# A change to a kernel

A Trainium2 kernel in raw Bass. Each change is traced through the code before it is run; then its result is given, and at the end why.

## The inputs

From the reference program:

~~~python
kernel_name = 'mk_adaln_d1_jaxref_r4_b8a0bd'
~~~

The reference program's inputs, by name, type and shape:

~~~text
L0_attn_hidden_states: float32 [32, 512, 256]
L0_attn_Wq: float32 [256, 256]
L0_attn_bq: float32 [256]
L0_attn_Wk: float32 [256, 256]
L0_attn_bk: float32 [256]
L0_attn_Wv: float32 [256, 256]
L0_attn_bv: float32 [256]
L0_attn_Wo: float32 [256, 256]
L0_attn_bo: float32 [256]
L0_attn_rel_bias: float32 [32, 16]
L0_ffn_w_gate: float32 [704, 256]
L0_ffn_w_up: float32 [704, 256]
L0_ffn_w_down: float32 [256, 704]
L0_c: float32 [32, 256]
L0_wmod: float32 [256, 1536]
~~~

## The kernel

This version passes the check below. Parts that the changes do not touch are left out, as marked.

~~~python
from contextlib import ExitStack
from functools import lru_cache
import numpy as np
import concourse.bass as bass
from concourse import mybir
F32 = mybir.dt.float32
F32R = mybir.dt.float32r
BF16 = mybir.dt.bfloat16
F16 = mybir.dt.float16
I32 = mybir.dt.int32
ALU = mybir.AluOpType
ACT = mybir.ActivationFunctionType
AX = mybir.AxisListType
P = 128
B, S, D = 32, 512, 256
H, HD = 16, 16
FF = 704
NT = S // P
DT = D // P
FT = -(-FF // P)
FR = FF - (FT - 1) * P
BLK = 16
BUCKETS, MAX_DIST = 32, 64
HALF = 64
# ... lines 25 to 36 left out
RING_S, RING_M = 2, 3
G4 = 4
C_ID, C_JLO, C_JHI, C_J2, C_IND, C_E, C_S0, C_S31, C_M = 0, 128, 256, 384, 512, 1024, 1536, 1664, 1792
C_W = C_M + 2 * NU + 4
def bucket_of(d):
    rp = max(d, 0)
# ... lines 43 to 52 left out
        for part in range(2):
# ... lines 54 to 57 left out
    for part in range(3):
# ... lines 59 to 72 left out
class Steps:
    def __init__(self, sem, names):
        self.sem, self.names = sem, names.split()
    def value(self, unit, name):
        return unit * len(self.names) + (self.names.index(name) + 1)
# ... lines 78 to 81 left out
def wait(eng, sem, value):
    if not (isinstance(value, int) and value <= 0):
        eng.wait_ge(sem, value)
def after(eng, steps, unit, name):
    wait(eng, steps.sem, steps.value(unit, name))
# ... lines 87 to 93 left out
JOBS = job_table()
# ... lines 95 to 118 left out
class Iteration:
# ... lines 120 to 129 left out
    def has_tile(self, s, lag):
        return self.steady or 0 <= NT * (self.n - 1) + s // 4 - 1 - lag < B * NT
    def tile(self, s, lag):
        return self.n * NT + (s // 4 - 1 - lag - NT)
    def half(self, shift):
# ... lines 135 to 137 left out
    def job(self, s, kind):
        at = [(t, k) for t, _, k in JOBS].index((s, kind))
# ... lines 140 to 144 left out
    def two_before(self, s, kind):
        at = [(t, k) for t, _, k in JOBS].index((s, kind))
# ... lines 147 to 149 left out
        past = [(m, t, k) for m in range(self.n - 2, self.n + 1) for i, (t, _, k) in enumerate(JOBS)
                if (m < self.n or i < at) and m >= FIRST and has_job(k, m, t)]
# ... lines 152 to 160 left out
def build(nc, x, wq, wk, wv, wo, bq, bk, bv, bo, rel, wg, wu, wd, c_t, wmod, cst, rows_dram, band_dram, parts_dram, out):
    with ExitStack() as ctx:
        def sb(name, shape, dt=F32):
            return ctx.enter_context(nc.sbuf_tensor(name, shape, dt))
        def sem(name):
# ... lines 166 to 172 stand in the diff
        values = sb("values", [P, 2, NT, H * VW + 32 - VW])
# ... lines 174 to 180 stand in the diff
        mod_col = sb("mod_col", [P, 4])
        band_t = sb("band_t", [P, H, P], F16)
        band_m = sb("band_m", [P, H, 3 * HALF], F16)
# ... lines 184 to 190 stand in the diff
        v_bias = sb("v_bias", [P, D])
        neg_half, eps = sb("neg_half", [P, NT]), sb("eps", [P, NT])
        wait_pad = sb("wait_pad", [P, 1])
# ... lines 194 to 203 stand in the diff
        xq_h, xq_l = sb("xq_h", [P, DT, P], F32R), sb("xq_l", [P, DT, P], F32R)
        tanh = sb("tanh", [P, 2, CHUNK])
# ... lines 206 to 212 stand in the diff
        ps_o = ctx.enter_context(nc.psum_tensor("ps_o", [P, S], F32))
        ps_x = ctx.enter_context(nc.psum_tensor("ps_x", [P, 2, S], F32))
        loaded, loaded2 = sem("weights_loaded"), sem("rows_loaded")
        setup_stored = sem("setup_stored")
        su_pe, su_act, su_dve, su_pool = sem("setup_pe"), sem("setup_act"), sem("setup_dve"), sem("setup_pool")
        x_loaded = sem("x_loaded")
        xres_loaded = [sem(f"xres_loaded_{t}") for t in range(NT)]
# ... lines 220 to 222 left out
        max_placed = [sem("max_placed_0"), sem("max_placed_1")]
        stored = [sem(f"stored_{t}") for t in range(NT)]
        scores_ready, exp_done, pv_done = sem("scores_ready"), sem("exp_done"), sem("pv_done")
# ... lines 226 to 228 left out
        a_dve = Steps(sem("a_dve"), "st0 st1 st2 st3 ag0 ag1 ag2 ag3 xh0 xh1 xh2 xh3")
        a_pool = Steps(sem("a_pool"), "eps rstd col")
        a_act = Steps(sem("a_act"), "h0a h0b h1a h1b p0 hi0 p1 hi1 p2 hi2 p3 hi3")
        mid_act = Steps(sem("mid_act"), "mid")
        rest_pool, low_pool = Steps(sem("rest_pool"), "rest"), Steps(sem("low_pool"), "low")
        v_dve = Steps(sem("v_dve"), "v0 v1")
        m_act = Steps(sem("m_act"), "rows")
        o_dve = Steps(sem("o_dve"), "recip ctx")
        f1_act = Steps(sem("f1_act"), "ctxT")
        f1_dve = Steps(sem("f1_dve"), "ctxl ga res st ag xh amax scale inv exp magic add sub")
        f1_pool = Steps(sem("f1_pool"), "xplus eps rstd mul add xn q")
# ... lines 240 to 246 stand in the diff
            if kind in TILEWISE:
# ... lines 248 to 254 stand in the diff
            if kind[0] == "x":
                return a_act, b, ("h0b", "h1b")[int(kind[2])]
            if kind[0] == "p":
# ... lines 258 to 260 left out
            if kind[0] == "m":
                return m_act, 2 * b + int(kind[1]), "rows"
            return o_dve, 4 * b + (s // 4 + 3) % 4, "ctx"
        raw = k_rows[0][:].rearrange("p h s -> p (h s)").bitcast(F32)
# ... lines 265 to 271 stand in the diff
        rel_sb = csb[0:BUCKETS, 2304:2304 + H]
        bo_sb = csb[0:B, 2560:2560 + D]
        mod = proj[:].rearrange("p a s -> p (a s)")[0:B, :]
        mod2 = x_in[:].rearrange("p t d -> p (t d)")[0:B, :]
        mrow = context[:].rearrange("p a t d -> p (a t d)")[0:B, 0:5 * D].rearrange("p (a d) -> p a d", a=5)
        mtmp = context[:].rearrange("p a t d -> p (a t d)")[0:B, 5 * D:8 * D].rearrange("p (a d) -> p a d", a=3)
# ... lines 278 to 284 stand in the diff
            "p (h u) -> p h u", h=H) for i in range(5)]
# ... lines 286 to 291 stand in the diff
            width = FF - n0
            return w[:, kt, 2 * n0 + op * width:2 * n0 + (op + 1) * width].rearrange("p (c n) -> p c n", c=1)
        def from_bank(job, w):
            return setup_a[:, job % 3, 0:w].rearrange("p (c n) -> p c n", c=2 if w > CHUNK else 1)
        x_v = x.rearrange("b (t p) d -> p b t d", p=P)
# ... lines 297 to 300 left out
        def _(sp):
            def load(dst, src):
                sp.dma_start(dst, src).then_inc(loaded, 16)
# ... lines 304 to 313 left out
            sp.wait_ge(su_pool, 1)
            for i, w in enumerate((wg, wu)):
                at = i * FT * D
# ... lines 317 to 320 left out
            sp.wait_ge(su_dve, SD["mrow"])
            sp.dma_start(rows_dram, mrow).then_inc(setup_stored, 16)
            sp.wait_ge(su_act, SA["band"])
            sp.dma_start(band_dram, band_sb).then_inc(setup_stored, 16)
            sp.wait_ge(setup_stored, 32)
            sp.wait_ge(su_pe, SP_["wT"])
            vec = band_dram
            for half in range(2):
                sp.dma_start(hank1[HALF * half:HALF * (half + 1)],
                             bass.AP(vec.tensor, vec.offset, [[1, HALF], [S, H], [1, P]])).then_inc(loaded2, 16)
            sp.dma_start(hank2, bass.AP(vec.tensor, vec.offset + 3 * HALF,
                                        [[1, P], [S, H], [1, 3 * HALF]])).then_inc(loaded2, 16)
            sp.wait_ge(su_dve, SD["end"])
            sp.wait_ge(su_act, SA["end"])
            def load_x(b):
                after(sp, a_act, b - 1, "h1b")
                sp.dma_start(x_in[:], x_v[:, bass.ds(b, 1), :, :].rearrange("p b t d -> p (b t) d")).then_inc(x_loaded, 16)
# ... lines 338 to 342 left out
            def replicate(it, half):
                wait(sp, scores_ready, 64 * it.n + 32 * (half + 1))
                for op, dst in ((0, q_rows[it.par]), (1, k_rows[it.par])):
                    wait(sp, parts_stored[2 * half + op], 16 * (it.n + 3))
                    src = parts_dram[it.par, half, op].rearrange("(h d) c n -> c d h n", d=HD)
                    for term, part in enumerate((TERMS_Q, TERMS_K)[op]):
                        sp.dma_start(dst[16 * term:16 * term + 16, 8 * half:8 * half + 8, :],
                                     src[part]).then_inc(replicated[half], 16)
            def emit(whole):
                it = whole
                n, par = it.n, it.par
                for s in range(16):
                    it = whole.fresh(sp, s)
                    n = it.n
                    if s in (10, 14) and it.has(2):
                        for p in ((0, 1) if s == 10 else (2, 3)):
                            after(sp, low_pool, 4 * (n + 2) + p, "low")
                            wait(sp, replicated[p // 2], 16 * N_REP * (n + 1))
                            sp.dma_start(parts_dram[par, p // 2, p % 2], parts[:, p % 2]).then_inc(parts_stored[p], 16)
                    if s == 11 and it.has(2):
                        replicate(it, 0)
                    if s == 0 and it.has(2):
                        load_x(n + 2)
                    if s == 12 and it.has(0):
# ... lines 367 to 374 stand in the diff
                        shift = 1 - half
                        if it.has(shift):
# ... lines 377 to 383 stand in the diff
                        sp.dma_start(out_v[:, bass.ds(it.tile(s, 2), 1), :].rearrange("p b d -> p (b d)"),
                                     x_mid[:, tt, :]).then_inc(stored[tt], 16)
                if it.has(2):
                    replicate(it, 1)
            iterations(sp, emit)
            for done in stored:
                sp.wait_ge(done, 16 * B)
        @block.tensor
        def _(pe):
            mm, tr = nc.tensor.matmul, nc.tensor.transpose
            pe.wait_ge(loaded, N_LOAD)
            pe.wait_ge(su_dve, SD["silu"])
            for n in range(3):
                for t in range(DT):
# ... lines 398 to 402 left out
            mm(setup_b[:, 1, H:2 * H], csb[0:BUCKETS, C_S31:C_S31 + P], rel_sb, start=True, stop=True).then_inc(su_pe, 1)
            pe.wait_ge(su_act, SA["ident"])
            pe.wait_ge(su_dve, SD["mrow"])
# ... lines 406 to 410 left out
            job = 0
            for op in range(2):
                for kt in range(DT):
                    for nts in (range(4), range(4, FT)):
                        if job >= 3:
                            pe.wait_ge(su_act, SA["w"] + job - 2)
                            pe.wait_ge(su_dve, SD["lo"] + job - 2)
                        for k, nt in enumerate(nts):
                            at = (op * FT + nt) * D + kt * P
                            m = tr(setup_a[:, job % 3, k * P:(k + 1) * P], raw[:, at:at + P], ident[:])
                        m.then_inc(su_pe, 1)
                        job += 1
# ... lines 423 to 429 stand in the diff
                m.then_inc(su_pe, 1)
                job += 1
            pe.wait_ge(su_dve, SD["end"])
            pe.wait_ge(su_act, SA["end"])
            pe.wait_ge(su_pool, SO["end"])
            def scores(it, s, j):
                h, kb = G4 * (s // 4) + j, s % 4
                at = 4 * s + j
                bank = at % RING_S
                if s % 8 == 0 and j == 0:
                    wait(pe, max_placed[s // 8], 16 * (it.n + 1))
                wait(pe, exp_done, it.n * 64 + ring_freed(at, RING_S))
                qr, kr = q_rows[it.par], k_rows[it.par]
                k0 = kb * P
# ... lines 444 to 448 left out
            def maxima(it, s, j):
# ... lines 450 to 454 left out
                if h % 8 == 0 and j == 0:
                    wait(pe, replicated[h // 8], 16 * N_REP * (b + 1))
                wait(pe, max_done, b * 64 + ring_freed(4 * h + j, RING_M))
                mm(ps_m[:, bank, :], q_rows[par][0:ROW_MAX, h, j * P:(j + 1) * P], k_rows[par][0:ROW_MAX, h, :],
                   start=True, stop=False)
                k0, c0 = (0, HALF) if j == 0 else (j * P - HALF, 0)
                mm(ps_m[:, bank, k0:j * P + P], rev[:, 2, :], band_m[:, h, c0:], start=False,
                   stop=True).then_inc(mscores_ready, 1)
            def weigh(it, s):
# ... lines 464 to 468 left out
                g, kb = u // 4, u % 4
                wait(pe, exp_done, prev * 64 + 4 * (u + 1))
                if u == 0:
                    after(pe, v_dve, prev, "v1")
                if kb == 0:
                    wait(pe, sum_copied, prev * 4 + g)
# ... lines 475 to 486 stand in the diff
                    return
                number, bank = it.job(s, kind)
                before = it.two_before(s, kind)
# ... lines 490 to 493 left out
                tile = it.tile(s, {"ctxT": 0, "wo": 0, "hT0": 2, "hT1": 2, "down": 2}.get(kind, 1))
                t = (s // 4 + 7 - {"ctxT": 0, "wo": 0, "hT0": 2, "hT1": 2, "down": 2}.get(kind, 1)) % NT
                if kind in ("xT0", "xT1"):
                    half = int(kind[2])
                    after(pe, a_dve, n + 2, f"xh{2 * half + 1}")
                    for k in range(2):
                        for dt in range(DT):
                            m = tr(ps[:, (k * DT + dt) * P:(k * DT + dt + 1) * P],
                                   x_in[:, 2 * half + k, dt * P:(dt + 1) * P], ident[:])
                elif kind[0] == "p":
                    p = int(kind[1])
                    w, half = (w_q, w_k)[p % 2], p // 2
# ... lines 506 to 516 left out
                elif kind in ("m0", "m1"):
                    half = int(kind[1])
                    shift = 1 - half
                    wait(pe, max_done, (n + shift) * 64 + 32 * (half + 1))
                    m = tr(ps[0:32, 0:P], neg_max[:, (par + shift) % 2, 32 * half:32 * half + 32], ident[:])
                elif kind == "oT":
                    g = (s // 4 + 3) % 4
                    wait(pe, sum_copied, (n if s >= 4 else n - 1) * 4 + g + 1)
                    for k in range(NT):
                        m = tr(ps[:, k * P:(k + 1) * P], o_t[:, k * P:(k + 1) * P], ident[:])
                elif kind == "ctxT":
# ... lines 528 to 530 left out
                    for dt in range(DT):
                        m = tr(ps[:, dt * P:(dt + 1) * P], context[:, bpar, t, dt * P:(dt + 1) * P], ident[:])
                elif kind == "wo":
                    after(pe, f1_dve, tile, "ctxl")
                    m = product(ps[:, 0:D], (ctx_h, ctx_l), (w_o_h, w_o_l))
                elif kind == "xqT":
                    after(pe, f1_pool, tile, "q")
                    for dt in range(DT):
                        m = tr(ps[:, dt * P:(dt + 1) * P], ffn_in[:, dt * P:(dt + 1) * P], ident[:])
# ... lines 540 to 546 stand in the diff
                        m = tr(ps[:, k * P:(k + 1) * P], hidden[:, t % 2, k * P:(k + 1) * P], ident[:])
                elif kind == "hT1":
                    after(pe, f3_pool, tile, "q")
# ... lines 550 to 559 stand in the diff
                for s in range(16):
                    it = whole.fresh(pe, s)
                    n = it.n
                    for j in range(4):
# ... lines 564 to 568 left out
                        for slot, pos, kind in JOBS:
                            if (slot, pos) == (s, j):
                                job(it, s, kind)
            iterations(pe, emit)
        @block.scalar
        def _(act):
            A = nc.scalar.activation
            act.wait_ge(loaded, N_LOAD)
            A(c_th, c_sb, ACT.Tanh, scale=0.5).then_inc(su_act, 1)
            A(ident[:], csb[:, C_ID:C_ID + P], ACT.Copy).then_inc(su_act, 1)
            act.wait_ge(su_pe, SP_["mod"])
            A(mod[:, 0:2 * S], setup_a[0:B, 0:2, :].rearrange("p a s -> p (a s)"), ACT.Copy).then_inc(su_act, 1)
            A(mod2[:, 0:S], setup_a[0:B, 2, :], ACT.Copy).then_inc(su_act, 1)
            act.wait_ge(su_pe, SP_["rel"])
            A(band_sb, setup_b[0:H, 0, :], ACT.Copy).then_inc(su_act, 1)
            A(c031, setup_b[:, 1, 0:2 * H], ACT.Copy).then_inc(su_act, 1)
            act.wait_ge(su_pe, SP_["modT"])
            A(mod_cols[:].rearrange("p b c -> p c b"), ps_x[:, 0, 0:4 * B].rearrange("p (c b) -> p c b", c=4),
              ACT.Copy).then_inc(su_act, 1)
            job = 0
            for op in range(2):
                for kt in range(DT):
                    for n0, w in ((0, 4 * P), (4 * P, FF - 4 * P)):
                        act.wait_ge(su_pe, SP_["modT"] + job + 1)
                        A(gate_up(w_gu_h, kt, op, n0), from_bank(job, w), ACT.Copy).then_inc(su_act, 1)
                        job += 1
# ... lines 595 to 601 stand in the diff
            def read_job(it, s, kind):
                number, bank = it.job(s, kind)
                act.wait_ge(job_ready, number + 1)
                return ps_x[:, bank, :]
            def emit(whole):
                it = whole
                n, par = it.n, it.par
                for s in range(16):
# ... lines 610 to 612 left out
                    for j in range(4):
                        if it.has(0):
                            e = n * 64 + (4 * s + j)
# ... lines 616 to 622 stand in the diff
                            if it.steady or 0 <= ob < B:
                                wait(act, pv_done, ob * 16 + 4 * (og + 1))
                                after(act, o_dve, ob * 4 + og - 1, "ctx")
                                A(o_t[:], ps_o[:], ACT.Copy).then_inc(sum_copied, 1)
                        if (s, j) in MID_AT and it.has(2):
                            p = MID_AT.index((s, j))
                            after(act, rest_pool, 4 * (n + 2) + p, "rest")
                            A(parts[:, p % 2, 1, :], proj[:, p % 2, :], ACT.Copy).then_inc(mid_act.sem, 1)
                        for slot, pos, kind in JOBS:
                            if (slot, pos) != (s, j) or not it.has_job(s, kind):
                                continue
                            if kind in ("xT0", "xT1"):
                                half = int(kind[2])
                                ps = read_job(it, s, kind)
# ... lines 637 to 639 left out
                                src = ps.rearrange("p (k t q) -> p k t q", k=2, t=DT)
                                for dt in range(DT):
                                    i = A(h_t[:, dt, 2 * half * P:(2 * half + 2) * P].rearrange("p (k q) -> p k q", k=2),
                                          src[:, :, dt, :], ACT.Identity, scale=mod_col[:, dt:dt + 1],
                                          bias=mod_col[:, 2 + dt:3 + dt]).then_inc(a_act.sem, 1)
                            elif kind[0] == "p":
                                p = int(kind[1])
                                ps = read_job(it, s, kind)
                                after(act, low_pool, 4 * (n + 2) + p - 2, "low")
                                wait(act, parts_stored[(p + 2) % 4], 16 * (n + 2 + p // 2))
                                for o in (proj[:, p % 2, :], parts[:, p % 2, 0, :]):
                                    A(o, ps, ACT.Identity, scale=1.0 if p % 2 else 0.25,
                                      bias=(b_q, b_k)[p % 2][:, p // 2:p // 2 + 1]).then_inc(a_act.sem, 1)
                            elif kind in ("m0", "m1"):
# ... lines 654 to 661 stand in the diff
                                i = A(ctx_h[:].rearrange("p a q -> p (a q)"), ps[:, 0:D], ACT.Copy).then_inc(f1_act.sem, 1)
                            elif kind == "xqT":
                                ps = read_job(it, s, kind)
                                after(act, f2_dve, it.tile(s, 2), "h2")
                                i = A(xq_h[:].rearrange("p a q -> p (a q)"), ps[:, 0:D], ACT.Copy).then_inc(f2_act.sem, 1)
                            elif kind[0] == "g":
                                c = int(kind[1])
                                ps = read_job(it, s, kind)
                                if c == 0:
                                    after(act, f2_dve, it.tile(s, 2), "h2")
                                if c == 2:
                                    after(act, f2_dve, it.tile(s, 1), "h0")
                                w = CHUNKS[c][1]
                                A(tanh[:, c % 2, 0:w], ps[:, 0:w], ACT.Tanh, scale=0.5).then_inc(f2_act.sem, 1)
# ... lines 676 to 686 stand in the diff
            v = nc.vector
            done = [0]
            def step(instr):
                done[0] += 1
                instr.then_inc(su_dve, 1)
                dve.wait_ge(su_dve, done[0])
            def mark(name):
                assert SD[name] == done[0], (name, done[0])
            dve.wait_ge(loaded, N_LOAD)
            dve.wait_ge(su_act, 1)
            step(v.scalar_tensor_tensor(c_th, c_th, 1.0, c_sb, ALU.add, ALU.mult))
            step(v.tensor_scalar(c_th, c_th, 0.5, None, ALU.mult))
            mark("silu")
            step(v.tensor_scalar(b_q[:], b_q[:], 0.25, None, ALU.mult))
            dve.wait_ge(su_act, SA["mod"])
# ... lines 702 to 732 left out
            dve.wait_ge(su_act, SA["rel"])
# ... lines 734 to 745 left out
            step(v.tensor_scalar(kc[3][CR], kcb[CR, 0], sel[0], sel[3], ALU.mult, ALU.add))
            step(v.scalar_tensor_tensor(kc[3][CR], kcb[CR, 1], sel[1], kc[3][CR], ALU.mult, ALU.add))
            step(v.scalar_tensor_tensor(kc[3][CR], kc[2][CR], sel[2], kc[3][CR], ALU.mult, ALU.add))
            ind = csb[CR, C_IND:C_IND + S]
            step(v.tensor_copy(x_in[CR].rearrange("p t d -> p (t d)")[:, 0:S], ind))
            ind = x_in[CR].rearrange("p t d -> p (t d)")[:, 0:S]
            step(v.tensor_copy(w_o_h[:], w_o_raw))
            step(v.tensor_tensor(w_o_l[:], w_o_raw, w_o_h[:].bitcast(F32), ALU.subtract))
            mark("lo")
            job = 0
            for op in range(2):
                for kt in range(DT):
                    for n0, w in ((0, 4 * P), (4 * P, FF - 4 * P)):
                        dve.wait_ge(su_act, SA["w"] + job + 1)
# ... lines 760 to 765 stand in the diff
            step(v.tensor_tensor(band_t[HALF:P], hank1[HALF:P], band_t[HALF:P], ALU.subtract))
            step(v.tensor_copy(band_m[:], hank2))
            step(v.memset(band_m[HALF:P, :, 2 * HALF:3 * HALF], 0.0))
            step(v.memset(band_m[0:HALF, :, 0:HALF], 0.0))
            for i in range(2):
                step(v.tensor_copy(k_rows[i][CR].rearrange("p h (u k) -> p h u k", k=HALF),
                                   kc[3][CR].unsqueeze(3).broadcast_to([P - ROWS_QK, H, NU, HALF])))
                step(v.tensor_copy(q_rows[i][CR], ind.unsqueeze(1).broadcast_to([P - ROWS_QK, H, S])))
            mark("end")
            dve.wait_ge(su_act, SA["end"])
            dve.wait_ge(su_pool, SO["end"])
            def read_job(it, s, kind):
                number, bank = it.job(s, kind)
                dve.wait_ge(job_ready, number + 1)
                return ps_x[:, bank, :]
            def blocks(ap):
                return ap.rearrange("p (a b) -> p a b", b=BLK)
            def reduce_max(it, s, j):
# ... lines 784 to 787 left out
                wait(dve, mscores_ready, b * 64 + (4 * h + j + 1))
# ... lines 789 to 792 left out
            def layer_norm_1(it, s, j):
                unit = it.n + 2
                if (s, j) in LN1_STATS:
                    t = LN1_STATS.index((s, j))
                    if t == 0:
                        wait(dve, x_loaded, 16 * (unit + 1))
# ... lines 799 to 806 left out
                if s == 4 and j in (2, 3):
                    for t in (2 * j - 4, 2 * j - 3):
                        v.tensor_scalar(x_in[:, t, :], x_in[:, t, :], mean_var[:, t, 0:1], rstd[:, t:t + 1],
                                        ALU.subtract, ALU.mult).then_inc(a_dve.sem, 1)
# ... lines 811 to 817 left out
            def normalize_context(it, s):
                og = (s // 4 + 3) % 4
                ob, opar = (it.n, it.par) if s >= 4 else (it.n - 1, 1 - it.par)
                unit = ob * 4 + og
# ... lines 822 to 832 left out
            def magic(steps, u, power, value):
                v.tensor_scalar(power.bitcast(I32), value.bitcast(I32), EXPONENT, None,
                                ALU.bitwise_and).then_inc(steps.sem, 1)
                after(dve, steps, u, "exp")
                v.tensor_scalar(power, power, 1.0, MAGIC, ALU.max, ALU.mult).then_inc(steps.sem, 1)
            def block_scales(steps, u, scale, inv, value):
                v.tensor_reduce(scale, blocks(value), AX.X, ALU.max, apply_absolute_value=True).then_inc(steps.sem, 1)
                after(dve, steps, u, "amax")
                v.tensor_scalar(scale, scale, 1.0 / 6.0, 1e-12, ALU.mult, ALU.max).then_inc(steps.sem, 1)
                after(dve, steps, u, "scale")
                v.reciprocal(inv, scale).then_inc(steps.sem, 1)
            def low_of(it, s, kind, by_act, by_dve, u, high, low):
                ps = read_job(it, s, kind)
# ... lines 846 to 851 stand in the diff
                t = (s // 4 + 7) % NT
# ... lines 853 to 863 stand in the diff
                if at == (1, 1):
                    after(dve, f1_dve, u, "res")
                    v.bn_stats(stats2[:], x_mid[:, t, :]).then_inc(f1_dve.sem, 1)
                    after(dve, f1_dve, u, "st")
                    v.memset(wait_pad[:], 0.0)
                    v.bn_aggr(mean_var2[:], stats2[:]).then_inc(f1_dve.sem, 1)
                if at == (1, 2):
                    after(dve, f1_pool, u, "rstd")
                    if it.has_job(s - 1, "xqT"):
                        wait(dve, job_ready, it.job(s - 1, "xqT")[0] + 1)
                    v.tensor_scalar(ffn_in[:], x_mid[:, t, :], mean_var2[:, 0:1], rstd2[:],
                                    ALU.subtract, ALU.mult).then_inc(f1_dve.sem, 1)
                if at == (2, 1):
                    after(dve, f1_pool, u, "add")
                    block_scales(f1_dve, u, scale2[:], inv2[:], ffn_in[:])
                if at == (2, 2):
# ... lines 880 to 882 left out
                    v.tensor_tensor(ffn_in[:], ffn_in[:], exp2[:], ALU.add).then_inc(f1_dve.sem, 1)
                if at == (2, 3):
                    after(dve, f1_dve, u, "add")
                    v.tensor_tensor(ffn_in[:], ffn_in[:], exp2[:], ALU.subtract).then_inc(f1_dve.sem, 1)
            def silu_times_up(it, job_slot, c):
# ... lines 888 to 892 left out
                v.scalar_tensor_tensor(tanh[:, c % 2, 0:w], tanh[:, c % 2, 0:w], 1.0, ps[:, 0:w], ALU.add,
                                       ALU.mult).then_inc(f2_dve.sem, 1)
# ... lines 895 to 897 left out
                v.scalar_tensor_tensor(hid[:, c0:c0 + w], tanh[:, c % 2, 0:w], 0.5, ps[:, w:2 * w],
                                       ALU.mult, ALU.mult).then_inc(f2_dve.sem, 1)
            def add_ffn(it, s):
                u = it.tile(s, 2)
                t = (s // 4 + 5) % NT
                rp = it.par if s < 12 else 1 - it.par
                ps = read_job(it, s, "down")
                v.tensor_tensor(exp2[:], ps[:, 0:D], mod_rows[:, rp, 4, :], ALU.mult).then_inc(f3_dve.sem, 1)
                after(dve, f3_dve, u, "gb")
                v.tensor_tensor(x_mid[:, t, :], exp2[:], x_mid[:, t, :], ALU.add).then_inc(f3_dve.sem, 1)
            def emit(whole):
                for s in range(16):
# ... lines 910 to 912 left out
                    for j in range(4):
                        at = (r, j)
                        if at == (0, 1) and it.has_tile(s, 0):
                            low_of(it, s, "ctxT", f1_act, f1_dve, it.tile(s, 0), ctx_h, ctx_l)
                        if at == (0, 3) and it.has_tile(s, 1):
                            low_of(it, s, "xqT", f2_act, f2_dve, it.tile(s, 1), xq_h, xq_l)
# ... lines 919 to 922 left out
                        if at == (1, 0) and it.has_tile(s, 0):
                            add_attention(it, s)
                        if at == (1, 2) and it.has_job(s, "oT"):
                            normalize_context(it, s)
# ... lines 927 to 932 stand in the diff
                        if it.has(2):
                            layer_norm_1(it, s, j)
                        if it.has_tile(s, 0):
                            ln2_and_fp4(it, s, at)
                        if it.has_tile(s, 1):
                            u = it.tile(s, 1)
                            hid = hidden[:, g % 2, :]
                            if at == (3, 0):
                                after(dve, f2_dve, u, "h2")
                                after(dve, f3_pool, u - 1, "q")
                                block_scales(f2_dve, u, scale3[:], inv3[:], hid)
                        if at == (3, 3) and it.has_tile(s, 1):
# ... lines 945 to 950 left out
        def _(pool):
            q = nc.gpsimd
            q.memset(raw[:, (FT - 1) * D:FT * D], 0.0)
            q.memset(raw[:, (2 * FT - 1) * D:2 * FT * D], 0.0).then_inc(su_pool, 1)
# ... lines 955 to 958 left out
            for k, (w, n) in enumerate(((raw[:, 0:NG], NG), (ex[:, 2560:2560 + 2 * FF], 2 * FF))):
# ... lines 960 to 964 left out
                pool.wait_ge(su_dve, SD[f"inv{k}"])
                q.tensor_tensor(xb, wb, b16(inv_w), ALU.mult).then_inc(su_pool, 1)
                pool.wait_ge(su_dve, SD[f"round{k}"])
                q.tensor_tensor(wb, xb, b16(amax_w), ALU.mult).then_inc(su_pool, 1)
            pool.wait_ge(su_dve, SD["end"])
            pool.wait_ge(su_act, SA["end"])
# ... lines 971 to 974 left out
            def rest(it, s):
                if s in REST_AT and it.has(2):
# ... lines 977 to 979 left out
                    q.tensor_tensor(pr, pr, parts[:, p % 2, 0, :], ALU.subtract).then_inc(rest_pool.sem, 1)
            def low(it, s):
                for p in range(4):
                    if s == LOW_AT[p] and it.has(2):
                        after(pool, mid_act, 4 * (it.n + 2) + p, "mid")
                        q.tensor_tensor(parts[:, p % 2, 2, :], proj[:, p % 2, :], parts[:, p % 2, 1, :],
                                        ALU.subtract).then_inc(low_pool.sem, 1)
            def emit(whole):
                for s in range(16):
# ... lines 989 to 991 left out
                    u, t = it.tile(s, 0), (g + 7) % NT
                    rp = 1 - par if s >= 4 else par
                    if s == 4 and it.has(2):
                        after(pool, a_dve, n + 2, "ag3")
                        q.tensor_tensor(mean_var[:, :, 1], mean_var[:, :, 1], eps[:], ALU.add).then_inc(a_pool.sem, 1)
# ... lines 997 to 999 left out
                        q.tensor_copy(mod_col[:], mod_cols[:, bass.ds(n + 2, 1), :].rearrange("p b c -> p (b c)")
                                      ).then_inc(a_pool.sem, 1)
                    rest(it, s)
                    if r == 0:
# ... lines 1004 to 1011 stand in the diff
                            after(pool, f3_dve, old, "magic")
                            q.tensor_tensor(hid, hid, exp3[:], ALU.add).then_inc(f3_pool.sem, 1)
                            after(pool, f3_pool, old, "add")
                            q.tensor_tensor(hid, hid, exp3[:], ALU.subtract).then_inc(f3_pool.sem, 1)
                            after(pool, f3_pool, old, "sub")
                            q.tensor_tensor(blocks(hid), blocks(hid), spread(scale3[:], FF // BLK),
                                            ALU.mult).then_inc(f3_pool.sem, 1)
                    if r == 1:
                        if it.has_tile(s, 0):
                            after(pool, f1_dve, u, "ag")
                            q.tensor_tensor(mean_var2[:, 1:2], mean_var2[:, 1:2], eps[:, 0:1],
                                            ALU.add).then_inc(f1_pool.sem, 1)
                            after(pool, f1_pool, u, "eps")
                            q.tensor_tensor(rstd2[:], mean_var2[:, 1:2], neg_half[:, 0:1], ALU.pow).then_inc(f1_pool.sem, 1)
                            after(pool, f1_dve, u, "xh")
                            q.tensor_tensor(ffn_in[:], ffn_in[:], mod_rows[:, rp, 2, :], ALU.mult).then_inc(f1_pool.sem, 1)
                            after(pool, f1_pool, u, "mul")
                            q.tensor_tensor(ffn_in[:], ffn_in[:], mod_rows[:, rp, 3, :], ALU.add).then_inc(f1_pool.sem, 1)
                        low(it, s)
                    if r == 2:
                        if it.has_tile(s, 0):
                            after(pool, f1_dve, u, "inv")
                            q.tensor_tensor(blocks(ffn_in[:]), blocks(ffn_in[:]), spread(inv2[:], D // BLK),
                                            ALU.mult).then_inc(f1_pool.sem, 1)
                            after(pool, f1_dve, u, "sub")
                            q.tensor_tensor(blocks(ffn_in[:]), blocks(ffn_in[:]), spread(scale2[:], D // BLK),
                                            ALU.mult).then_inc(f1_pool.sem, 1)
                    if r == 3 and it.has_tile(s, 1):
                        hid = hidden[:, g % 2, :]
                        after(pool, f2_dve, it.tile(s, 1), "inv")
                        q.tensor_tensor(blocks(hid), blocks(hid), spread(inv3[:], FF // BLK),
                                        ALU.mult).then_inc(f2_pool.sem, 1)
            iterations(pool, emit)
# ... lines 1045 to 1051 stand in the diff
    import concourse.bacc as bacc
    from concourse.bass_utils import run_bass_kernel_spmd
    def get(name):
        return np.ascontiguousarray(inputs["L0_" + name])
    arrays = {
        "x": get("attn_hidden_states"), "wq": get("attn_Wq"), "wk": get("attn_Wk"), "wv": get("attn_Wv"),
        "wo": get("attn_Wo"), "bq": np.ascontiguousarray(get("attn_bq").reshape(DT, P).T),
        "bk": np.ascontiguousarray(get("attn_bk").reshape(DT, P).T), "bv": get("attn_bv"), "bo": get("attn_bo"),
# ... lines 1060 to 1064 left out
    rows = nc.dram_tensor("mod_rows_dram", (B, 5, D), F32, kind="Internal").ap()
# ... lines 1066 to 1071 left out
~~~

## The check

Each version is built for the chip and then run in the instruction-level simulator with its race detector on. The run must end, and the outputs must be finite and agree with the reference within bounds. A version can fail by a data race, a semaphore race, a deadlock, NaN or inf, wrong values, a read of memory that it has not written, or a refusal by the build. The simulator fills memory that was never written with NaN and refuses most reads of bytes that still belong to an earlier tile. The race detector takes semaphore waits and drains, with what follows from them, as order. Queue order serves between TensorE's matmuls and transposes, except in the row-tile case below; on another engine it does not order a compute instruction's write after an earlier compute instruction's read, whatever the distance. It also counts as data races, when nothing orders them, two engines on one PSUM bank and 32-partition quadrant, reads included; two matmuls from different row tiles of one tiling mode into one bank and quadrant; and two Pool instructions in which different Q7 cores both read or both write the same 16 partitions, the cores being counted from each operand's start partition. A wait on an engine's compute instruction covers its earlier compute instructions. Most reads of SBUF or PSUM bytes last written under another tensor's name are refused, padding included.

## Change 1, to the kernel above

~~~diff
--- before.py
+++ after.py
@@ -166,7 +166,7 @@
             return ctx.enter_context(nc.semaphore(name))
         q_rows = [sb(f"q_rows{i}", [P, H, S], BF16) for i in range(2)]
         k_rows = [sb(f"k_rows{i}", [P, H, S], BF16) for i in range(2)]
-        probs = sb("probs", [P, 2, G4, S])
+        probs = sb("probs", [P, 6, S])
         parts = sb("parts", [P, 2, 3, S], BF16)
         proj = sb("proj", [P, 2, S])
         h_t = sb("h_t", [P, DT, S])
@@ -174,7 +174,6 @@
         x_in = sb("x_in", [P, NT, D])
         o_t = sb("o_t", [P, S])
         context = sb("context", [P, 2, NT, D])
-        x_res = sb("x_res", [P, 2, D])
         x_mid = sb("x_mid", [P, NT, D])
         mod_rows = sb("mod_rows", [P, 2, 5, D])
         mod_cols = sb("mod_cols", [P, B, 4])
@@ -184,7 +183,7 @@
         w_q, w_k, w_v = (sb(n, [P, DT, D]) for n in ("w_q", "w_k", "w_v"))
         w_o_h, w_o_l = sb("w_o_h", [P, DT, D], F32R), sb("w_o_l", [P, DT, D], F32R)
         w_gu_h, w_gu_l = sb("w_gu_h", [P, DT, 2 * FF], F32R), sb("w_gu_l", [P, DT, 2 * FF], F32R)
-        w_dn = sb("w_dn", [P, FT, D])
+        w_dn_h, w_dn_l = sb("w_dn_h", [P, FT, D], F32R), sb("w_dn_l", [P, FT, D], F32R)
         ident = sb("ident", [P, P])
         rev = sb("rev", [P, 3, P], F16)
         b_q, b_k = sb("b_q", [P, DT]), sb("b_k", [P, DT])
@@ -194,10 +193,9 @@
         stats, mean_var, rstd = sb("stats", [P, NT, 6]), sb("mean_var", [P, NT, 2]), sb("rstd", [P, NT])
         stats2, mean_var2, rstd2 = sb("stats2", [P, 6]), sb("mean_var2", [P, 2]), sb("rstd2", [P, 1])
         neg_max = sb("neg_max", [P, 2, H * NT])
-        max_rows = sb("max_rows", [32, 2, P], BF16)
+        max_rows = sb("max_rows", [32, P], BF16)
         denom = sb("denom", [P, NT, G4])
         ctx_h, ctx_l = sb("ctx_h", [P, DT, P], F32R), sb("ctx_l", [P, DT, P], F32R)
-        x_plus = sb("x_plus", [P, D])
         ffn_in = sb("ffn_in", [P, D])
         exp2 = sb("exp2", [P, D])
         scale2, inv2 = sb("scale2", [P, D // BLK]), sb("inv2", [P, D // BLK])
@@ -206,7 +204,7 @@
         hidden = sb("hidden", [P, 2, FF])
         exp3 = sb("exp3", [P, FF])
         scale3, inv3 = sb("scale3", [P, FF // BLK]), sb("inv3", [P, FF // BLK])
-        hq_t = sb("hq_t", [P, FT, P])
+        hq_h, hq_l = sb("hq_h", [P, FT, P], F32R), sb("hq_l", [P, FT, P], F32R)
         rings = ctx.enter_context(nc.psum_tensor("rings", [P, RING_S + RING_M, S], F32))
         ps_s, ps_m = rings[:, 0:RING_S, :], rings[:, RING_S:, :]
         setup_a, setup_b = rings[:, 0:3, :], rings[:, 3:5, :]
@@ -240,7 +238,7 @@
         f2_act = Steps(sem("f2_act"), "xqT tanh0 tanh1 tanh2")
         f2_dve = Steps(sem("f2_dve"), "xql u0 h0 u1 h1 u2 h2 amax scale inv")
         f2_pool = Steps(sem("f2_pool"), "xn")
-        f3_dve = Steps(sem("f3_dve"), "exp magic gb out")
+        f3_dve = Steps(sem("f3_dve"), "exp magic hql0 hql1 hql2 gb out")
         f3_pool = Steps(sem("f3_pool"), "add sub q")
         f3_act = Steps(sem("f3_act"), "hT0 hT1 hT1r")
         def reader(n, s, kind):
@@ -248,7 +246,7 @@
                 tile = tile_of(kind, n, s)
                 steps, name = {
                     "ctxT": (f1_dve, "ctxl"), "wo": (f1_dve, "ga"), "xqT": (f2_dve, "xql"), "g0": (f2_dve, "h0"),
-                    "g1": (f2_dve, "h1"), "g2": (f2_dve, "h2"), "hT0": (f3_act, "hT0"), "hT1": (f3_act, "hT1r"),
+                    "g1": (f2_dve, "h1"), "g2": (f2_dve, "h2"), "hT0": (f3_dve, "hql0"), "hT1": (f3_dve, "hql2"),
                     "down": (f3_dve, "gb")}[kind]
                 return steps, tile, name
             b = batch_of(kind, n, s)
@@ -265,7 +263,7 @@
         nrm = k_rows[1][:].rearrange("p h s -> p (h s)").bitcast(F32)
         ex = q_rows[0][:].rearrange("p h s -> p (h s)").bitcast(F32)
         csb = q_rows[1][:].rearrange("p h s -> p (h s)").bitcast(F32)
-        wm = probs[:].rearrange("p a j s -> p (a j s)")
+        wm = probs[:].rearrange("p a s -> p (a s)")
         wmod_sb = wm[:, 0:DT * 6 * D].rearrange("p (t n) -> p t n", t=DT)
         c_sb = csb[:, 2048:2048 + DT * B].rearrange("p (t b) -> p t b", t=DT)
         c_th = csb[:, 2176:2176 + DT * B].rearrange("p (t b) -> p t b", t=DT)
@@ -278,7 +276,7 @@
         band_sb = h_t[:].rearrange("p a s -> p (a s)")[0:H, 0:S]
         hank1 = wm[:, 0:H * P].rearrange("p (h n) -> p h n", h=H)
         hank2 = nrm[:, 0:H * 3 * HALF].rearrange("p (h n) -> p h n", h=H)
-        amax_w, inv_w = x_res[:, 0, :], x_res[:, 1, :]
+        amax_w, inv_w = (hidden[:].rearrange("p a n -> p (a n)")[:, i:i + 256] for i in (512, 768))
         w_o_raw = hidden[:].rearrange("p a n -> p (a n)")[:, 0:DT * D].rearrange("p (t n) -> p t n", t=DT)
         c031 = x_mid[:].rearrange("p t d -> p (t d)")[:, 0:2 * H]
         kc = [x_mid[:].rearrange("p t d -> p (t d)")[:, 64 + P * i:64 + P * (i + 1)].rearrange(
@@ -286,6 +284,8 @@
         kcb = parts[:].rearrange("p a c s -> p (a c s)")[:, 0:2 * P].rearrange("p (a h u) -> p a h u", a=2, h=H)
         CR = slice(ROWS_QK, P)
         NG = 2 * FT * D
+        def prob(unit, j):
+            return probs[:, 2 * (unit % 2) + j if j < 2 else 2 + j, :]
         def gate_up(w, kt, op, n0):
             if n0 == 0:
                 return w[:, kt, 0:4 * CHUNK].rearrange("p (c o n) -> p c o n", c=2, o=2)[:, :, op, :]
@@ -367,8 +367,8 @@
                         load_rows(n, par)
                     if s % 4 == 0 and it.has_tile(s, -1):
                         t = s // 4
-                        after(sp, f1_pool, it.tile(s, -1) - 2, "xplus")
-                        sp.dma_start(x_res[:, t % 2, :], x_v[:, bass.ds(n - 1, 1), t, :].rearrange("p b d -> p (b d)")
+                        wait(sp, stored[t], 16 * (n - 1))
+                        sp.dma_start(x_mid[:, t, :], x_v[:, bass.ds(n - 1, 1), t, :].rearrange("p b d -> p (b d)")
                                      ).then_inc(xres_loaded[t], 16)
                     if s in (3, 12):
                         half = 0 if s == 12 else 1
@@ -377,7 +377,7 @@
                             qr = q_rows[(par + shift) % 2]
                             after(sp, m_act, 2 * (n + shift) + half, "rows")
                             sp.dma_start(qr[ROW_MAX:ROW_MAX + 1, 8 * half:8 * half + 8, :].rearrange(
-                                "p h (b q) -> p (h b) q", q=P), max_rows[:, half, :]).then_inc(max_placed[half], 16)
+                                "p h (b q) -> p (h b) q", q=P), max_rows[:]).then_inc(max_placed[half], 16)
                     if s % 4 == 3 and it.has_tile(s, 2):
                         after(sp, f3_dve, it.tile(s, 2), "out")
                         tt = (s // 4 + NT - 3) % NT
@@ -423,7 +423,7 @@
             for kt in range(FT):
                 kn = P if kt < FT - 1 else FR
                 pe.wait_ge(su_act, SA["w"] + job - 2)
-                pe.wait_ge(su_dve, SD["lo"] + min(job - 2, 4 * DT))
+                pe.wait_ge(su_dve, SD["lo"] + job - 2)
                 for nt in range(DT):
                     m = tr(setup_a[0:kn, job % 3, nt * P:(nt + 1) * P],
                            ex[:, 2560 + nt * FF + kt * P:2560 + nt * FF + kt * P + kn], ident[:])
@@ -475,12 +475,13 @@
                 for j in range(G4):
                     h = G4 * g + j
                     m = mm(ps_o[32 * j:32 * j + 32, :], values[:, par, kb, h * VW:h * VW + 32],
-                           probs[:, u % 2, j, :], start=kb == 0, stop=kb == NT - 1)
+                           prob(u, j), start=kb == 0, stop=kb == NT - 1)
                 m.then_inc(pv_done, 1)
-            def product(out, left, right, columns=slice(None)):
-                terms = [(a, b, dt) for dt in range(DT) for a, b in ((0, 0), (0, 1), (1, 0))]
+            def product(out, left, right, tiles=DT, columns=slice(None)):
+                terms = [(a, b, dt) for dt in range(tiles) for a, b in ((0, 0), (0, 1), (1, 0))]
                 for i, (a, b, dt) in enumerate(terms):
-                    m = mm(out, left[a][:, dt, :], right[b][:, dt, columns], start=i == 0, stop=i == len(terms) - 1)
+                    kn = P if dt < FT - 1 else FR
+                    m = mm(out, left[a][0:kn, dt, :], right[b][0:kn, dt, columns], start=i == 0, stop=i == len(terms) - 1)
                 return m
             def job(it, s, kind):
                 if not it.has_job(s, kind):
@@ -540,7 +541,7 @@
                 elif kind[0] == "g":
                     c, w = CHUNKS[int(kind[1])]
                     after(pe, f2_dve, tile, "xql")
-                    m = product(ps[:, 0:2 * w], (xq_h, xq_l), (w_gu_h, w_gu_l), slice(2 * c, 2 * c + 2 * w))
+                    m = product(ps[:, 0:2 * w], (xq_h, xq_l), (w_gu_h, w_gu_l), DT, slice(2 * c, 2 * c + 2 * w))
                 elif kind == "hT0":
                     after(pe, f3_pool, tile, "q")
                     for k in range(4):
@@ -550,10 +551,8 @@
                     tr(ps[:, 0:P], hidden[:, t % 2, 4 * P:5 * P], ident[:])
                     m = tr(ps[0:FR, P:2 * P], hidden[:, t % 2, 5 * P:FF], ident[:])
                 elif kind == "down":
-                    after(pe, f3_act, tile, "hT1r")
-                    for k in range(FT):
-                        kn = P if k < FT - 1 else FR
-                        m = mm(ps[:, 0:D], hq_t[0:kn, k, :], w_dn[0:kn, k, :], start=k == 0, stop=k == FT - 1)
+                    after(pe, f3_dve, tile, "hql2")
+                    m = product(ps[:, 0:D], (hq_h, hq_l), (w_dn_h, w_dn_l), FT)
                 m.then_inc(job_ready, 1)
             def emit(whole):
                 it = whole
@@ -595,7 +594,7 @@
             for kt in range(FT):
                 kn = P if kt < FT - 1 else FR
                 act.wait_ge(su_pe, SP_["modT"] + job + 1)
-                A(w_dn[0:kn, kt, :], setup_a[0:kn, job % 3, 0:D], ACT.Copy).then_inc(su_act, 1)
+                A(w_dn_h[0:kn, kt, :], setup_a[0:kn, job % 3, 0:D], ACT.Copy).then_inc(su_act, 1)
                 job += 1
             act.wait_ge(su_dve, SD["end"])
             act.wait_ge(su_pool, SO["end"])
@@ -616,7 +615,9 @@
                             wait(act, scores_ready, e + 1)
                             if j == 0:
                                 wait(act, pv_done, n * 16 + (s - 1))
-                            A(probs[:, s % 2, j, :], ps_s[:, (4 * s + j) % RING_S, :], ACT.Exp).then_inc(exp_done, 1)
+                            if j == 2:
+                                wait(act, pv_done, n * 16 + s)
+                            A(prob(s, j), ps_s[:, (4 * s + j) % RING_S, :], ACT.Exp).then_inc(exp_done, 1)
                         if (r, j) == (0, 1):
                             ob = n if s >= 4 else n - 1
                             og = (g + 3) % 4
@@ -654,8 +655,8 @@
                                 half = int(kind[1])
                                 b = n + 1 - half
                                 ps = read_job(it, s, kind)
-                                wait(act, max_placed[half], 16 * b)
-                                i = A(max_rows[:, half, :], ps[0:32, 0:P], ACT.Copy).then_inc(m_act.sem, 1)
+                                wait(act, max_placed[1 - half], 16 * (b + half))
+                                i = A(max_rows[:], ps[0:32, 0:P], ACT.Copy).then_inc(m_act.sem, 1)
                             elif kind == "ctxT":
                                 ps = read_job(it, s, kind)
                                 after(act, f1_dve, it.tile(s, 1), "ga")
@@ -676,11 +677,11 @@
                             elif kind == "hT0":
                                 ps = read_job(it, s, kind)
                                 after(act, f3_dve, it.tile(s, 3), "gb")
-                                i = A(hq_t[:, 0:4, :].rearrange("p a q -> p (a q)"), ps, ACT.Copy).then_inc(f3_act.sem, 1)
+                                i = A(hq_h[:, 0:4, :].rearrange("p a q -> p (a q)"), ps, ACT.Copy).then_inc(f3_act.sem, 1)
                             elif kind == "hT1":
                                 ps = read_job(it, s, kind)
-                                A(hq_t[:, 4, :], ps[:, 0:P], ACT.Copy).then_inc(f3_act.sem, 1)
-                                i = A(hq_t[0:FR, 5, :], ps[0:FR, P:2 * P], ACT.Copy).then_inc(f3_act.sem, 1)
+                                A(hq_h[:, 4, :], ps[:, 0:P], ACT.Copy).then_inc(f3_act.sem, 1)
+                                i = A(hq_h[0:FR, 5, :], ps[0:FR, P:2 * P], ACT.Copy).then_inc(f3_act.sem, 1)
             iterations(act, emit)
         @block.vector
         def _(dve):
@@ -760,6 +761,12 @@
                         step(v.tensor_tensor(gate_up(w_gu_l, kt, op, n0), from_bank(job, w),
                                              gate_up(w_gu_h, kt, op, n0).bitcast(F32), ALU.subtract))
                         job += 1
+            for kt in range(FT):
+                kn = P if kt < FT - 1 else FR
+                dve.wait_ge(su_act, SA["w"] + job + 1)
+                step(v.tensor_tensor(w_dn_l[0:kn, kt, :], setup_a[0:kn, job % 3, 0:D], w_dn_h[0:kn, kt, :].bitcast(F32),
+                                     ALU.subtract))
+                job += 1
             dve.wait_ge(su_pe, SP_["wT"])
             dve.wait_ge(loaded2, 48)
             step(v.tensor_copy(band_t[:], hank1))
@@ -846,6 +853,14 @@
                 after(dve, by_act, u, kind)
                 v.tensor_tensor(low[:].rearrange("p a q -> p (a q)"), ps[:, 0:D],
                                 high[:].rearrange("p a q -> p (a q)").bitcast(F32), ALU.subtract).then_inc(by_dve.sem, 1)
+            def low_of_hidden(it, s, part):
+                ps = read_job(it, s, f"hT{part}")
+                after(dve, f3_act, it.tile(s, 2), ("hT0", "hT1r")[part])
+                for k0, k1, kn in ((0, 4, P),) if part == 0 else ((4, 5, P), (5, 6, FR)):
+                    cols = (k0 - 4 * part) * P
+                    v.tensor_tensor(hq_l[0:kn, k0:k1, :].rearrange("p a q -> p (a q)"), ps[0:kn, cols:cols + (k1 - k0) * P],
+                                    hq_h[0:kn, k0:k1, :].rearrange("p a q -> p (a q)").bitcast(F32),
+                                    ALU.subtract).then_inc(f3_dve.sem, 1)
             def add_attention(it, s):
                 par, n = it.par, it.n
                 u = it.tile(s, 0)
@@ -853,11 +868,10 @@
                 rp = 1 - par if s >= 4 else par
                 ps = read_job(it, s - 1, "wo")
                 wait(dve, rows_loaded[rp], 16 * (it.half(-1 if s >= 4 else -2) + 1))
-                wait(dve, stored[t], 16 * (n - 1 if s >= 4 else n - 2))
-                v.tensor_tensor(x_mid[:, t, :], ps[:, 0:D], mod_rows[:, rp, 0, :], ALU.mult).then_inc(f1_dve.sem, 1)
+                v.tensor_tensor(exp2[:], ps[:, 0:D], mod_rows[:, rp, 0, :], ALU.mult).then_inc(f1_dve.sem, 1)
                 after(dve, f1_pool, u, "xplus")
                 after(dve, f1_dve, u, "ga")
-                v.tensor_tensor(x_mid[:, t, :], x_mid[:, t, :], x_plus[:], ALU.add).then_inc(f1_dve.sem, 1)
+                v.tensor_tensor(x_mid[:, t, :], exp2[:], x_mid[:, t, :], ALU.add).then_inc(f1_dve.sem, 1)
             def ln2_and_fp4(it, s, at):
                 u = it.tile(s, 0)
                 t = (s // 4 + 7) % NT
@@ -927,6 +941,8 @@
                         if at in CHUNK_AT and it.has_tile(s, 1):
                             c = CHUNK_AT[at]
                             silu_times_up(it, s - 1 if c == 1 else s, c)
+                        if at in ((2, 1), (2, 2)) and it.has_tile(s, 2):
+                            low_of_hidden(it, s, j - 1)
                         if at == (3, 1) and it.has_tile(s, 2):
                             add_ffn(it, s)
                         reduce_max(it, s, j)
@@ -1004,8 +1020,7 @@
                         if it.has_tile(s, 0):
                             wait(pool, xres_loaded[t], 16 * ((n if s >= 4 else n - 1)))
                             wait(pool, rows_loaded[rp], 16 * (it.half(-1 if s >= 4 else -2) + 1))
-                            after(pool, f1_dve, u - 1, "res")
-                            q.tensor_tensor(x_plus[:], x_res[:, t % 2, :], mod_rows[:, rp, 1, :],
+                            q.tensor_tensor(x_mid[:, t, :], x_mid[:, t, :], mod_rows[:, rp, 1, :],
                                             ALU.add).then_inc(f1_pool.sem, 1)
                         if it.has_tile(s, 2):
                             old, hid = it.tile(s, 2), hidden[:, (g + 1) % 2, :]
@@ -1045,7 +1060,7 @@
 SP_ = {"mod": 1, "rel": 2, "modT": 3, "wT": 3 + 4 * DT + FT}
 SA = {"ident": 2, "mod": 4, "band": 5, "rel": 6, "w": 7, "end": 7 + 4 * DT + FT}
 SD = {"silu": 2, "mrow": 19, "inv0": 22, "round0": 26, "inv1": 29, "round1": 33, "lo": 49,
-      "end": 49 + 4 * DT + 5 + 4}
+      "end": 49 + 4 * DT + FT + 5 + 4}
 SO = {"wq": 7, "end": 7}
 _INS = ["x", "wq", "wk", "wv", "wo", "bq", "bk", "bv", "bo", "rel", "wg", "wu", "wd", "c_t", "wmod", "cst"]
 def kernel(**inputs):
~~~

### Trace

1. The hunks in order.
 - `probs` becomes `[P,6,S]`; `x_res` and `x_plus` go.
 - `w_dn` splits into `w_dn_h`/`w_dn_l`, and `hq_t` into `hq_h`/`hq_l`, all F32R.
 - `max_rows` becomes one `[32,P]` buffer.
 - `f3_dve` gains hql0..2, and the readers of hT0/hT1 move to DVE.
 - `wm`, `amax_w` and `inv_w` are re-viewed; `prob(unit,j)` is new.
 - SP loads the residual straight into `x_mid` behind `stored[t]`; the max-row DMA source changes.
 - PE: the setup wait, `product` over `tiles`, and `down` as a product.
 - ACT: w_dn_h copies, a new wait at j==2, max_rows waits, hq_h copies.
 - DVE: six setup steps, `low_of_hidden`, and `add_attention` through `exp2`.
 - Pool: xplus in place in `x_mid`. `SD["end"]` grows by FT.

2. Does SBUF still fit? The change in bytes per partition is -4096 (probs), -2048 (x_res), -1024 (x_plus), -256 (max_rows), +6144 (w_dn), +3072 (hq), so +1792.
 - Total, with CHUNK=256 (implied by `4*CHUNK` against 4P) and VW taken as 17: q/k rows 65536, probs 12288, parts 6144, proj 4096, h_t 4096, values 9184, x_in 4096, o_t 2048, context 8192, x_mid 4096, mod_rows 10240, mod_cols and mod_col 528. That is 130544.
 - band_t and band_m 10240, w_q/k/v 6144, w_o 4096, w_gu 22528, w_dn 12288, ident 512, rev 768, biases 16, v_bias 1024, small pads 36. That brings 188196.
 - Statistics 180, neg_max 512, max_rows 256, denom 64, ctx 2048, ffn_in and exp2 2048, scale2/inv2 128, xq 2048, tanh 2048, hidden 5632, exp3 2816, scale3/inv3 352, hq 6144. That brings 212472.
 - Rounding small tensors to 32 bytes adds about 232, giving 212704. The Trainium skill's SBUF page gives about 208 KiB usable, 212992. It fits narrowly; VW is an inference.

3. Views: `wm` has 3072 floats and `wmod_sb` needs 2*6*256 = 3072; hank1 needs 2048. `amax_w` and `inv_w` lie at 512..1024 of hidden's 1408, while `w_o_raw` is 0..512. These are disjoint.

4. Setup w_dn jobs are 8..13. Bank job%3 is reused from job-3, whose DVE step is number lo+job-2.
 - `pe.wait_ge(su_dve, SD["lo"] + job - 2)` matches; for job 13 it is lo+11.
 - DVE waits `SA["w"] + job + 1` before it reads the bank ACT read, so ACT and DVE do not collide there.
 - DVE reaches lo+14 before it waits wT, so no cycle forms.
 - Step count: 49+8+6, then copy, subtract, copy and two memsets (5), then 4. This equals the new constant.

5. `probs`: j<2 uses slots 0..3 by parity and j≥2 uses 4 and 5. At s=5, exp j=0 waits for n*16+4, so units 0..3 are done, and slots 2 and 3 (unit 3) are free. At j=2 it waits for n*16+5, so unit 4 is done, and slots 4 and 5 are free. At s=0 the wait is n*16, so the previous batch is finished; at n=0 it is skipped.

6. Can the j==2 wait hang? Exp(s,2) needs PV(s-1), and scores(s+1,0) needs exp(s,2) through the two-bank ring. So PE must issue PV(s-1) before scores(s+1,0).
 - The placement of `weigh` is left out. However, ACT at (4,1) already waits `pv_done` n*16+4 before exp(4,2), and scores index 20 needs exp 18. PV(3) must therefore already precede scores(5,0), and the same placement serves every s.
 - PV(4) needs `sum_copied` for group 0, which is issued at ACT (4,1), before exp(5,2).
 - PV(0) needs v1, whose slot is not printed. No printed line ties it to exp(1,2).

7. Residual in `x_mid`: in iteration n, slot 4t loads batch n-1 tile t. The earlier occupant is batch n-2, so n-1 stores must be complete: `wait(sp, stored[t], 16 * (n - 1))`.
 - The batch n-2 stores for tiles 1, 2 and 3 are issued at s=3, 7 and 11 of iteration n, and tile 0 at s=15 of n-1. Each precedes its load at s=4, 8, 12 and 0, so SP does not wait on its own future.
 - At n=1 the wait is zero, and SP has already waited for DVE's and ACT's setup ends, which cover the `c031`/`kc` use.
 - Last batch, n=32: the wait is 16*31, met by batches 0..30.

8. Removed waits: DVE's `stored` wait is replaced by a chain: store complete, load, `xres_loaded[t]` on Pool, xplus, then DVE's write. Pool's res(u-1) wait guarded only `x_plus` among printed buffers. Pool now writes `x_mid[t]` after its DMA has landed. At s=4 it waits 16*n for tile 0 of batch n-1, which is the right count.

9. `exp2` in `add_attention`: could ga overwrite it while out of the older tile still reads? DRAIN or queue order does not serve. Out is issued at (3,1). The lines after (3,3) are partly omitted, but `f3_dve` is ordered exp, magic, and Pool needs magic at r=0, so `magic` with its wait for "exp" lies between. That wait is on a DVE instruction after out and so covers it. After res, (1,1) waits "res" before the magic at (2,2) rewrites `exp2`. The suspicion closes, with the magic's exact slot inferred.

10. `max_rows`: m0 for batch b must follow placement of half 1 of b-1, count b; the code waits `max_placed[1]` 16*b. m1 for batch b must follow half 0 of b, count b+1; the code waits `max_placed[0]` 16*(b+1). For b=0 these are 0 and 16. SP places half 0 at s=12 and half 1 at s=3 of the next iteration, alternating.

11. `low_of_hidden`: it waits job_ready, then f3_act hT0 or hT1r, so ACT has left the bank. PE reuses the bank after hql0 or hql2.
 - Order on DVE is exp, magic, hql0 at (2,1), hql1 and hql2 at (2,2), gb, out at (3,1): seven steps, as named.
 - ACT rewrites `hq_h` only after gb of the previous tile. DVE rewrites `hq_l` after it read that tile's down, so PE has finished.
 - `it.job(s,"hT0")` needs hT0/hT1 in slot r=2; JOBS is not printed.

12. `down`: 18 matmuls, and for dt=5 kn=64 reads rows 0..63, exactly those ACT and DVE wrote in both operands. DT=2 never takes the short branch. Both operands are F32R, and every row tile starts at partition 0. The split carries high·high, high·low and low·high.

13. No fault is found in the printed lines. The riskiest new access is the residual DMA into `x_mid[:, t, :]`, closed by `wait(sp, stored[t], 16 * (n - 1))`. What remains is the narrow SBUF margin and the unseen JOBS placement. The forecast is a pass.

Verdict before the run: it passes the check (chance of passing: 79 in 100).

### Result

The version passed the check.

## Why change 1 passed

A near version failed with a data race:

~~~text
PsumBankConflict: PSUM bank conflict (core 0): DVE READ(ps_x) and the earlier Activation READ(ps_x) both use PSUM bank 6, partitions 0-31, and nothing orders them: the earlier instruction is Activation instruction #232 and engine DVE is only synchronized with Activation instructions through #231.
Prior Instruction I-10568 : ACT Activation out=[dt.float32r@hq_h_set+640:[[768, 64], [1, 128]]] in=[dt.float32@ps_x_set+128:[[1024, 64], [1, 128]], 0, 1, 0] func=ActivationFunctionType.Copy  update:S[f3_act]++1
[cut]
~~~

From that version to this one:

~~~diff
--- before.py
+++ after.py
@@ -856,6 +856,6 @@
             def low_of_hidden(it, s, part):
                 ps = read_job(it, s, f"hT{part}")
-                for i, (k0, k1, kn) in enumerate(((0, 4, P),) if part == 0 else ((4, 5, P), (5, 6, FR))):
-                    after(dve, f3_act, it.tile(s, 2), ("hT0", "hT1", "hT1r")[part + i])
+                after(dve, f3_act, it.tile(s, 2), ("hT0", "hT1r")[part])
+                for k0, k1, kn in ((0, 4, P),) if part == 0 else ((4, 5, P), (5, 6, FR)):
                     cols = (k0 - 4 * part) * P
                     v.tensor_tensor(hq_l[0:kn, k0:k1, :].rearrange("p a q -> p (a q)"), ps[0:kn, cols:cols + (k1 - k0) * P],
~~~

The easiest place to break was the shared read of an hT1 bank. ACT empties it with two copies, into `hq_h[:, 4, :]` (step hT1) and then into `hq_h[0:FR, 5, :]` (step hT1r). DVE then reads the same bank in `low_of_hidden` to form `hq_l`.

The near version waited step by step, so its first DVE subtract of part 1 needed only "hT1". That covers the bytes it uses, but ACT's second copy may still be reading the bank. The message shows this. The prior instruction writes `hq_h_set+640` (5 × 128, so k=5, 64 partitions) from `ps_x_set+128`, and DVE is synchronized only through #231, not #232. The two reads touch different columns, yet both use bank 6, partitions 0-31. That the DVE side is the k=4 subtract is likely; its instruction is cut.

The passing version runs `after(dve, f3_act, it.tile(s, 2), ("hT0", "hT1r")[part])` before either subtract, so ACT has left the bank. PE refills it only after "hql2", through `reader`.

The rule is in the message and in the Trainium skill's PSUM page: two engines on one bank and quadrant collide, reads included.

On a chip. No chip run of this version is shown, and a pass in the simulator leaves that open.

The trace in hindsight. Step 11 decided it: it waits "hT0 or hT1r, so ACT has left the bank", which is the line the near version lacked. Step 13 ranked the residual DMA as riskiest; its line does hold.

One slip, in step 5: "At s=0 the wait is n*16" is true for j==2 only. At j==0 the code gives n*16-1, so units 0 to 14 of the previous batch are done. That suffices, because slots 0 and 1 were last read by unit 14.

Step 2's 212472 bytes recount correctly but rest on VW=17. Step 6 leaned on the unprinted placement of `weigh` and the v1 slot, step 9 on the unprinted exp/magic slots, step 11 on JOBS. The pass settles that the build fits and that no hang or race appears there in the simulator.

To carry over. When a second engine starts reading a PSUM bank and quadrant that another engine empties in several instructions, check that it waits for the last of them, not merely for the one covering its own columns.
